# A change to a kernel

A Trainium2 kernel in raw Bass. Each change is traced through the code before it is run; then its result is given, and at the end why.

## The inputs

From the reference program:

~~~python
kernel_name = 'mk_metaformer_d1_conv_nchw96_r2_35d614'
~~~

The reference program's inputs, by name, type and shape:

~~~text
x: float32 [4, 48, 128, 128]
L0_conv_w_pc: float32 [12, 12, 3, 3]
L0_conv_w_in: float32 [254, 48, 1, 1]
L0_conv_fft_w: float32 [254, 1, 1, 8, 5]
L0_conv_w_out: float32 [48, 127, 1, 1]
L0_ffn_W1: float32 [192, 48]
L0_ffn_b1: float32 [192]
L0_ffn_W2: float32 [48, 192]
L0_ffn_b2: float32 [48]
~~~

## The kernel

This version passes the check below. Parts that the changes do not touch are left out, as marked.

~~~python
from contextlib import ExitStack
import numpy as np
import concourse.bass as bass
from concourse import mybir
F32 = mybir.dt.float32
F16 = mybir.dt.float16
F8 = mybir.dt.float8e5
ALU = mybir.AluOpType
ACT = mybir.ActivationFunctionType
AX_X = mybir.AxisListType.X
BATCH, CH, H, W = 4, 48, 128, 128
CC = CH // 4
HID2 = 2 * int(CH * 2.66)
HID = HID2 // 2
FF = 4 * CH
PATCH = 8
NF = PATCH * PATCH
# ... lines 18 to 23 left out
HALF = 64
SPAN = HALF + CH
XSPAN = 2 * CH
TSPAN = SPAN + 1
PW = W + 2
PR = H + 2
PLANE = BATCH * PR * PW
SROW = 2 * PATCH
CG = SROW // 2
# ... lines 33 to 36 left out
KSPAN = HALF + KC
KP = 2 * 3 * CC
def transform_constants():
# ... lines 40 to 65 left out
    return f32(fwd.reshape(PX, 2 * NF)), f32(inv.reshape(2 * NF, PX)), f32(sel), np.eye(128, dtype=np.float32)
def metaformer_kernel(nc, x, w_pc, w_in, fft_w, w_out, w1, b1, w2, b2, fwd_d, inv_d, sel_d, eye_d, out):
    with ExitStack() as ctx:
        def sb(name, shape, dt=F32):
            return ctx.enter_context(nc.sbuf_tensor(name, shape, dt))
        def sem(name):
            return ctx.enter_context(nc.semaphore(name))
        eye = sb("eye", [128, 128])
# ... lines 74 to 80 left out
        raw_w2 = sb("raw_w2", [CH, FF])
        raw_pc = sb("raw_pc", [KP, 3, CC])
        raw_b = sb("raw_b", [128, 3])
        b8 = sb("b8", [128, 3], F8)
        bq = sb("bq", [128, 3])
        win32 = sb("win32", [KC, HID2])
        win = sb("win", [128, 2, HID2], F16)
        wt32 = sb("wt32", [40, HID2])
        freq_w = sb("freq_w", [2 * NF, 2, HID2])
        wout = sb("wout", [HID, HALF])
        pc32 = sb("pc32", [KP, 3, CC])
        wpc = sb("wpc", [KP, 3, 32], F16)
        l1 = sb("l1", [128, 3, 128], F8)
        l1h = sb("l1h", [128, 3, 128], F16)
        eye8 = sb("eye8", [128, 128], F8)
        l2 = sb("l2", [128, 3, 128], F8)
# ... lines 97 to 109 left out
        cx = sb("cx", [CC * CG, 2, 2 * W])
        crm = sb("crm", [CC * CG, 2, 2, 2 * W])
        cz = sb("cz", [CC * CG, 2 * W])
        cz16 = sb("cz16", [CC * CG, 2, 2, 2, PW], F16)
        taps = sb("taps", [KP, SROW * PW], F16)
# ... lines 115 to 131 left out
        bank = [ctx.enter_context(nc.psum_tensor(f"misc{i}", [128, 512], F32)) for i in range(4)]
        mixp = [ctx.enter_context(nc.psum_tensor(f"mixp{i}", [128, 512], F32)) for i in range(2)]
        inva = ctx.enter_context(nc.psum_tensor("inva", [128, 512], F32))
        invb = ctx.enter_context(nc.psum_tensor("invb", [128, 512], F32))
        rm_d = nc.dram_tensor("rm_scratch", [2, 2, SROW, W], F32).ap()
        cz_d = nc.dram_tensor("cz_scratch", [2, CC, BATCH * PR, PW], F16).ap()
        eye_in = sem("eye_in")
        const_in = sem("const_in")
        bias_in = sem("bias_in")
# ... lines 141 to 147 left out
        cz_out = [sem(f"cz_out{p}") for p in range(2)]
        col_in = sem("col_in")
        out_stored = sem("out_stored")
        wT = sem("wT")
# ... lines 152 to 163 left out
        xord_ready = sem("xord_ready")
# ... lines 165 to 169 left out
        rmT_ready = sem("rmT_ready")
        tpix_ready = sem("tpix_ready")
        q16_ready = sem("q16_ready")
        hid16_ready = sem("hid16_ready")
        hid8_ready = sem("hid8_ready")
        y16_ready = sem("y16_ready")
        row_zeroed = sem("row_zeroed")
        small_set = sem("small_set")
        zeroed = sem("zeroed")
# ... lines 179 to 184 stand in the diff
        mr_ready = sem("mr_ready")
        lo_ready = sem("lo_ready")
        gmix_ready = sem("gmix_ready")
        h_ready = sem("h_ready")
        tch_ready = sem("tch_ready")
        mean2 = sem("mean2")
        stat2 = sem("stat2")
        qpix_ready = sem("qpix_ready")
        relu_ready = sem("relu_ready")
# ... lines 194 to 202 left out
        cz_ready = sem("cz_ready")
# ... lines 204 to 212 left out
        def upto(count, most=None):
            if not isinstance(count, int):
                return count
            return max(count if most is None else min(count, most), 0)
        FIRST, LAST = 8, STEPS - 8
        DRAIN = STEPS + 3
        OLDER, OLD, NEW = STEPS - 3, STEPS - 2, STEPS - 1
        UNROLL = 8
        def live(t, behind):
            u, c = t
            return (not isinstance(u, int)) or 0 <= c - behind < STEPS
        def at(t, behind):
            u, c = t
            return c - behind if isinstance(u, int) else UNROLL * u + (c - behind)
        def nth(t, behind):
            u, c = t
            return (c - behind) // 2 if isinstance(u, int) else UNROLL // 2 * u + (c - behind) // 2
        def ring(t, behind, size=2):
            return (t[1] - behind) % size
        def run(eng, step, setup=None, first=None):
# ... lines 233 to 238 left out
            for t in range(LAST, DRAIN):
                step((0, t))
        def image(n):
            return n // SPI
        halves = lambda t: t.rearrange("p i (j c) -> p (i j) c", j=2)
        channels = lambda b: b[:].rearrange("p (i c) -> p i c", c=HALF)[:, :, 0:CH]
        tiles = lambda t: t.rearrange("p (r i w) -> p i r w", r=PATCH, w=TW)
        by_step = lambda d: d.rearrange("b c (s j r) w -> b s j c (r w)", s=SPI, j=2)
        xv, ov = by_step(x), by_step(out)
# ... lines 248 to 253 stand in the diff
                n = at(t, behind)
                for j in range(2):
                    sp.dma_start(xin[CH * j:CH * j + CH, ring(t, behind), :],
                                 xv[image(n), n % SPI, j]).then_inc(x_in[ring(t, behind)], 16)
            def load_cx(t, behind):
                n = at(t, behind)
                sp.dma_start(cx[:, ring(t, behind)], x_rows[image(n), n % SPI, 0:CC])\
                  .then_inc(cx_in[ring(t, behind)], 16)
            def load_res(t, behind):
                n = at(t, behind)
                for j in range(2):
                    sp.dma_start(xres[HALF * j:HALF * j + CH, ring(t, behind), :],
                                 xv[image(n), n % SPI, j]).then_inc(xres_in[ring(t, behind)], 16)
            sp.dma_start(eye[:], eye_d).then_inc(eye_in, 16)
            load_x((0, 0), 0)
            load_cx((0, 0), 0)
            load_x((0, 0), -1)
# ... lines 271 to 275 left out
            sp.dma_start(raw_out[:], w_out.rearrange("o c a b -> o (c a b)")).then_inc(const_in, 16)
            sp.dma_start(raw_w1[:], w1.rearrange("(g p) c -> p g c", g=2)).then_inc(const_in, 16)
            sp.dma_start(raw_w2[:], w2).then_inc(const_in, 16)
            for dst, src in ((sel, sel_d), (fwd, fwd_d), (inv, inv_d)):
                sp.dma_start(dst[:], src).then_inc(const_in, 16)
            def setup():
                sp.wait_ge(zeroed, 1)
                with nc.allow_non_contiguous_dma(reason="small weights, once"):
                    for part in range(2):
# ... lines 285 to 290 stand in the diff
                sp.wait_ge(rm_in[ring(t, 0)], upto(32 * nth(t, 0)))
                sp.sem_inc(sp_held, 1)
                for kind in range(2):
                    for j in range(2):
                        q = (kind * 2 + j) * PAIRS
                        dst = rm_d[ring(t, 0), kind, j * PATCH:(j + 1) * PATCH]
                        sp.dma_start(dst.rearrange("r (i w) -> i r w", w=TW),
                                     rm_t[q:q + PAIRS, :].rearrange("i (r w) -> i r w", w=TW))\
                          .then_inc(rm_out, 16)
            def rows_in(t):
                a = at(t, 0)
                if isinstance(a, int) and a == 1:
                    sp.wait_ge(rm_out1, 64)
                else:
                    sp.wait_ge(rm_out, upto(64 * max(a, 1)))
                sp.wait_ge(csub, upto(a - 1))
                sp.sem_inc(sp_held, 1)
                for kind in range(2):
                    src = rm_d[ring(t, 0), kind].rearrange("(g q) w -> g (q w)", g=CG)
                    sp.dma_start(crm[:, ring(t, 0), kind, :], src.unsqueeze(0).to_broadcast([CC, CG, 2 * W]))\
                      .then_inc(rm_in[ring(t, 0)], 16)
# ... lines 312 to 318 stand in the diff
                if live(t, 3):
                    sp.wait_ge(tch_ready, upto(2 * (n - 1)))
                    sp.sem_inc(sp_held, 1)
                    load_res(t, 3)
# ... lines 323 to 328 stand in the diff
                    load_cx(t, 0)
                if early:
                    rows_in(t)
# ... lines 332 to 342 stand in the diff
                        sp.wait_ge(pads_out, 16 * 4)
                    for ahead in range(2):
                        sp.wait_ge(cz_out[ring(t, 2 - ahead)], upto(32 * (nth(t, 2 - ahead) + 1), 16 * STEPS))
                    sp.sem_inc(sp_held, 1)
                    sp.wait_ge(stream_done, upto(c))
                    sp.sem_inc(sp_held, 1)
                    src = bass.AP(cz_d.tensor, rows16(c) * PW, [[PLANE, 2 * CC], [PW, 3], [1, SROW * PW]])
                    sp.dma_start(taps[:], src).then_inc(col_in, 16)
                if live(t, 6):
                    sp.wait_ge(out_ready, upto(l + 1))
                    sp.sem_inc(sp_held, 1)
                    for j in range(2):
                        sp.dma_start(ov[image(l), l % SPI, j], ob[HALF * j:HALF * j + CH, :])\
                          .then_inc(out_stored, 16)
# ... lines 357 to 362 stand in the diff
                for j in range(2):
                    sp.dma_start(ov[image(l), l % SPI, j], done[HALF * j:HALF * j + CH, :]).then_inc(out_stored, 16)
            sp.wait_ge(out_stored, 32 * (STEPS + 1))
            for p in range(2):
                sp.wait_ge(cz_out[p], 16 * STEPS)
            sp.wait_ge(rm_out, 64 * (STEPS - 1))
            sp.wait_ge(rm_out1, 64)
        @block.tensor
        def _(pe):
            def setup():
                pe.wait_ge(const_in, 16 * (9 + 6))
                for g in range(2):
                    pe.transpose(inva[0:KC, g * HID:(g + 1) * HID], raw_in[:, g, :], eye[0:HID, 0:HID])
                    pe.transpose(inva[0:40, HID2 + g * HID:HID2 + (g + 1) * HID], raw_fft[:, g, :], eye[0:HID, 0:HID])
                pe.transpose(invb[0:HID, 0:CH], raw_out[:], eye[0:CH, 0:CH])
                for g in range(2):
                    pe.transpose(invb[0:CH, 64 + g * 96:64 + (g + 1) * 96], raw_w1[:, g, :], eye[0:96, 0:96])
                pe.transpose(mixp[0][0:128, 0:CH], raw_w2[:, 0:128], eye[0:CH, 0:CH])
                pe.transpose(mixp[0][0:64, 64:64 + CH], raw_w2[:, 128:FF], eye[0:CH, 0:CH]).then_inc(wT, 1)
                pe.wait_ge(wT_out, 1)
                pe.matmul(mixp[1][:, 0:HID2], sel[:], wt32[:], start=True, stop=True).then_inc(wT, 1)
            def mix(t, s):
                n = at(t, 3)
                if isinstance(t[0], int) and n == 0:
# ... lines 387 to 391 left out
                pair = bank if s == 1 else mixp
                for e in range(2):
                    for zpart, wpart in ((zh, 0), (zl, 0), (zh, 1), (zl, 1)):
                        for q in range(2):
                            r0 = HALF * q
                            mm = pe.matmul(pair[q][:, e * HID2:(e + 1) * HID2],
# ... lines 398 to 402 left out
            def inverse(t, behind, s, between=None):
# ... lines 404 to 413 left out
                for q in range(4):
                    mm = pe.matmul(invb[0:HID, q * PX:(q + 1) * PX], gmix[:, s % 2, q, HID:HID2], inv[:],
                                   start=True, stop=True, skip_group_check=True)
                mm.then_inc(inv_done, 1)
            def project(t, half, dst):
                m = at(t, 4)
                pe.wait_ge(h_ready, upto(4 * m + 2 * half + 2))
                for j in range(2):
                    mm = pe.matmul(dst[HALF * j:HALF * j + HALF, :], wout[:], hbuf[:, half, j, :, :],
                                   start=True, stop=True, skip_group_check=True)
                mm.then_inc(proj_done, 1)
            def stream(t):
                a, c, n, m = (at(t, d) for d in (0, 2, 3, 4))
                if isinstance(t[0], int) and c == 0:
                    pe.wait_ge(set_done, 1)
# ... lines 429 to 432 left out
                if live(t, 0) and not (isinstance(t[0], int) and a == 0):
# ... lines 434 to 438 left out
                        w0 = 2 * TW * g + dx
                        src = rows[:, :, w0:w0 + 2 * TW].rearrange("p r (i w) -> p i r w", w=TW)
                        mm = pe.matmul(bank[3][32 * g:32 * g + 32, :], wpc[:, dx, :], src,
                                       start=(dx == 0), stop=(dx == 2), skip_group_check=True)
                mm.then_inc(stream_done, 1)
            def convolve(t):
                c = at(t, 2)
                pe.wait_ge(convs_ready, upto(c + 1))
# ... lines 447 to 456 stand in the diff
                pe.wait_ge(mr_ready, upto(a + 1))
                pe.wait_ge(mr_half, upto(a + 1))
                if isinstance(t[0], int):
                    pe.wait_ge(lo_ready, upto(2 * n + 2))
                pe.wait_ge(rmT_ready, upto(a))
                pe.wait_ge(tsq_ready, upto(2 * m + 2))
                pe.transpose(bank[3][0:32, 0:128], rm[:].rearrange("p a j i -> p (a j i)"), eye[:])\
                  .then_inc(rmT_done, 1)
            def hidden(t, c, g, dst):
                r0, r1 = ((0, CH), (HALF, SPAN), (0, SPAN))[g]
                pe.matmul(dst[:], l1h[r0:r1, g, :], q16[r0:r1, 4 * c:4 * c + 4, :], start=True, stop=True,
                          skip_group_check=True).then_inc(hid_done, 1)
            def second_layer(t):
                n, l = at(t, 3), at(t, 6)
                pair = mixp
# ... lines 472 to 474 left out
                for c in range(2):
                    for g in range(2):
                        r0 = HALF * g
                        pe.matmul(pair[c][r0:r0 + HALF, :], l2[:, g, r0:r0 + HALF], hid8[:, 3 * c + g, :],
                                  start=True, stop=False, skip_group_check=True)
                for c in range(2):
# ... lines 481 to 483 left out
                    for r0 in (0, HALF):
                        mm = pe.matmul(pair[c][r0:r0 + HALF, :], l2[:, 2, r0:r0 + HALF], hid8[:, 3 * c + 2, :],
                                       start=False, stop=True, skip_group_check=True)
                    mm.then_inc(y_done, 1)
            def turn_tokens(t):
                a, n, k, l = (at(t, d) for d in (0, 3, 5, 6))
                peeled = not FIRST <= t[1] < LAST
                pe.wait_ge(qpix_ready, upto(k + 1))
                pe.wait_ge(gmix_ready, upto(8 * n + 4, 8 * STEPS))
                if peeled:
# ... lines 494 to 500 left out
            def turn_rest(t):
                m = at(t, 4)
                pe.wait_ge(tch_ready, upto(2 * m + 2))
                for i in range(PAIRS):
                    mm = pe.transpose(bank[2 + i // 4][:, (i % 4) * 128:(i % 4) * 128 + TSPAN],
                                      tch[0:TSPAN, ring(t, 4, 4), i, :], eye[0:TSPAN, 0:TSPAN])
                    if i % 4 == 3:
                        mm.then_inc(tT_done, 1)
            def drain():
                def project_half(half, dst):
                    for j in range(2):
                        mm = pe.matmul(dst[HALF * j:HALF * j + HALF, :], wout[:], hbuf[:, half, j, :, :],
                                       start=True, stop=True, skip_group_check=True)
                    mm.then_inc(proj_done, 1)
                def turn_rest_half(half, dst):
                    pe.wait_ge(tch_ready, 2 * NEW + half + 1)
                    for i in range(4):
                        mm = pe.transpose(dst[:, i * 128:i * 128 + TSPAN], tch[0:TSPAN, NEW % 4, 4 * half + i, :],
                                          eye[0:TSPAN, 0:TSPAN])
                    mm.then_inc(tT_done, 1)
                def turn_tokens_half(half, dst):
                    for i in range(4):
                        mm = pe.matmul(dst[:, i * PX:(i + 1) * PX], qpix[:, 4 * half + i, :], eye8[:],
                                       start=True, stop=True, skip_group_check=True)
                    mm.then_inc(qT_done, 1)
                def first_layer(k, c, dst):
                    pe.wait_ge(q16_ready, 2 * k + c + 1)
                    for g in range(3):
                        hidden(t, c, g, dst[g])
                def second_layer_half(c, dst):
                    for g in range(2):
                        r0 = HALF * g
                        pe.matmul(dst[r0:r0 + HALF, :], l2[:, g, r0:r0 + HALF], hid8[:, 3 * c + g, :],
                                  start=True, stop=False, skip_group_check=True)
                    for r0 in (0, HALF):
                        mm = pe.matmul(dst[r0:r0 + HALF, :], l2[:, 2, r0:r0 + HALF], hid8[:, 3 * c + 2, :],
# ... lines 537 to 542 left out
                def between():
                    pe.wait_ge(hid8_ready, 6 * OLDER + 3)
                    second_layer_half(0, mixp[0])
# ... lines 546 to 552 left out
                project_half(1, mixp[1])
                pe.wait_ge(hid8_ready, 6 * OLD)
                pe.wait_ge(y16_ready, 2 * OLDER + 1)
                second_layer_half(1, mixp[0])
                pe.wait_ge(tpix_ready, 2 * NEW + 1)
                pe.wait_ge(tsq_ready, 2 * NEW + 1)
                first_layer(OLD, 0, (bank[0], bank[2], invb))
# ... lines 560 to 562 left out
                first_layer(OLD, 1, (bank[1], inva, mixp[1]))
# ... lines 564 to 570 left out
                first_layer(NEW, 0, (bank[2], invb, bank[3]))
# ... lines 572 to 574 left out
                second_layer_half(0, mixp[0])
# ... lines 576 to 579 left out
                first_layer(NEW, 1, (bank[0], mixp[1], bank[1]))
# ... lines 581 to 591 left out
                second_layer_half(1, invb)
            def step(t):
                a, n, m, k, l = (at(t, d) for d in (0, 3, 4, 5, 6))
                peeled = not FIRST <= t[1] < LAST
                if peeled:
# ... lines 597 to 606 left out
                if live(t, 0):
                    if not peeled:
                        pe.wait_ge(hid16_ready, upto(6 * l + 5))
                    if peeled and a == 0:
                        pe.wait_ge(eye_in, 16)
                    pe.wait_ge(xord_ready, upto(a + 1))
                    for i in range(PAIRS):
                        mm = pe.transpose(bank[i // 4][:, (i % 4) * 128:(i % 4) * 128 + XSPAN],
                                          xord[:, i * PX:(i + 1) * PX], eye[0:XSPAN, 0:XSPAN])
                        if i % 4 == 3:
                            mm.then_inc(xT_done, 1)
                    if peeled and a == 1:
                        rows(t, 1)
                if live(t, 3):
                    if not peeled:
                        pe.wait_ge(rmT_ready, upto(a))
                    pe.wait_ge(conv_read, upto(n + 1))
                    pe.wait_ge(zpix_ready, upto(n + 1))
                    for i in range(PAIRS):
                        if i == 4:
                            pe.wait_ge(xsq_ready, upto(2 * a + 1, 2 * STEPS))
                        mm = pe.matmul(bank[(3, 0)[i // 4]][0:KSPAN, (i % 4) * PX:(i % 4 + 1) * PX],
                                       zpix[:, ring(t, 3), i, 0:KSPAN], fwd[:], start=True, stop=True,
                                       skip_group_check=True)
                        if i % 4 == 3:
                            mm.then_inc(coef_done, 1)
# ... lines 633 to 640 stand in the diff
                    mix(t, 1)
                if live(t, 4):
                    pe.wait_ge(lo_ready, upto(2 * n + 1, 2 * STEPS))
                    project(t, 0, bank[3])
                    pe.wait_ge(hid16_ready, upto(6 * l + 6))
                    project(t, 1, bank[2])
                if live(t, 6):
                    second_layer(t)
                if live(t, 3):
                    inverse(t, 3, 0)
                if live(t, 5):
                    turn_tokens(t)
                if live(t, 4):
                    turn_rest(t)
                if live(t, 3):
                    pe.wait_ge(y16_ready, upto(2 * l + 2))
# ... lines 657 to 662 stand in the diff
                    hidden(t, 0, 2, bank[2])
                turn = live(t, 0) and not (peeled and a == 0)
                if live(t, 3):
# ... lines 666 to 675 stand in the diff
                        keep_busy(2)
                if live(t, 3):
                    mix(t, 3)
                if live(t, 5):
                    pe.wait_ge(hid16_ready, upto(6 * k + 2))
                    hidden(t, 1, 0, bank[0])
                    hidden(t, 1, 1, bank[1])
                    pe.wait_ge(hid16_ready, upto(6 * k + 3))
                    hidden(t, 1, 2, bank[2])
                if live(t, 2):
                    convolve(t)
                    if peeled and a == 2:
                        keep_busy(3)
# ... lines 689 to 693 left out
        def _(act):
# ... lines 695 to 699 left out
            def accumulators(t, c, groups):
                k = at(t, 5)
                for g in groups:
                    act.wait_ge(hid_done, upto(6 * k + 3 * c + g + 1))
                    act.wait_ge(hid8_ready, upto(6 * (k - 1) + 3 * c + g + 1))
                    act.activation(hid16[:, 3 * c + g, :], bank[g][:], ACT.Copy).then_inc(hid16_ready, 1)
            def activations(k, c, groups):
                for g in groups:
# ... lines 708 to 711 left out
                    act.activation(hid8[:, 3 * c + g, :], hid16[:, 3 * c + g, :], ACT.Copy, saturate=False)\
                       .then_inc(hid8_ready, 1)
            def rows(t, behind):
                a = at(t, behind)
                second = isinstance(a, int) and a == 1
# ... lines 717 to 719 left out
                act.activation((rm_t1 if second else rm_t)[:], bank[3][0:32, 0:128], ACT.Copy).then_inc(rmT_ready, 1)
            def rows_out(t, behind):
                a = at(t, behind)
                act.wait_ge(rmT_ready, upto(a + 1))
                rows_of, sent = (rm_t1, rm_out1) if a == 1 else (rm_t, rm_out)
                for kind in range(2):
                    for j in range(2):
                        q = (kind * 2 + j) * PAIRS
                        dst = rm_d[ring(t, behind), kind, j * PATCH:(j + 1) * PATCH]
# ... lines 729 to 743 stand in the diff
                act.wait_ge(xT_done, upto(2 * a))
                act.activation(xord[:].rearrange("p (i r w) -> p i r w", r=PATCH, w=TW),
                                tiles(xin[:, ring(t, behind), :]), ACT.Copy).then_inc(xord_ready, 1)
            act.wait_ge(row_zeroed, 1)
            for part in range(2):
                for r in (0, PR - 1):
                    images = cz_d[part].rearrange("c (b r) w -> c b r w", b=BATCH)
                    act.dma_start(images[:, :, r, :], zero_row[0:CC, :].unsqueeze(1).to_broadcast([CC, BATCH, PW]))\
                      .then_inc(pads_out, 16)
            order_x((0, 0), 0)
            def tokens(t):
                k = at(t, 5)
                for q in range(2):
                    act.wait_ge(qT_done, upto(2 * k + q + 1))
                    act.wait_ge(hid_done, upto(6 * k))
                    act.activation(q16[:, 4 * q:4 * q + 4, :].rearrange("p i c -> p (i c)"),
                                   bank[q][0:SPAN, :], ACT.Copy)\
                       .then_inc(q16_ready, 1)
            def rest(t):
                m = at(t, 4)
                for q in range(2):
# ... lines 765 to 769 left out
                    act.activation(tpix[:, 4 * q:4 * q + 4, 0:TSPAN], src, ACT.Copy).then_inc(tpix_ready, 1)
# ... lines 771 to 774 left out
            def sums(t, halves_of):
                l = at(t, 6)
                pair = mixp
                act.wait_ge(out_ready, upto(l))
                for q in halves_of:
                    act.wait_ge(y_done, upto(2 * l + q + 1))
                    act.activation(y16[:, 4 * q:4 * q + 4, :].rearrange("p i c -> p (i c)"),
                                   pair[q][0:SPAN, :], ACT.Copy).then_inc(y16_ready, 1)
            def drain():
                def convert(k, c, g, tile=None):
                    act.wait_ge(relu_ready, 6 * k + 3 * c + g + 1)
                    act.wait_ge(y_done, 2 * (k - 1) + c + 1)
                    act.activation(hid8[:, 3 * c + g, :], hid16[:, 3 * c + g, :], ACT.Copy, saturate=False)\
                       .then_inc(hid8_ready, 1)
                def rest_half(half, src):
# ... lines 790 to 794 left out
                    act.activation(tpix[:, 4 * half:4 * half + 4, 0:TSPAN],
                                   src[:].rearrange("p (i c) -> p i c", c=128)[:, :, 0:TSPAN],
                                   ACT.Copy).then_inc(tpix_ready, 1)
                    act.activation(tsq[:, 8 * half:8 * half + 8, :], channels(src), ACT.Square).then_inc(tsq_ready, 1)
                def tokens_half(k, half, src):
                    act.wait_ge(qT_done, 2 * k + half + 1)
                    act.wait_ge(hid_done, 6 * (k - 1) + 3 * half + 3)
                    act.activation(q16[:, 4 * half:4 * half + 4, :].rearrange("p i c -> p (i c)"),
                                   src[0:SPAN, :], ACT.Copy).then_inc(q16_ready, 1)
                def accumulate(k, c, g, src, converted):
                    act.wait_ge(hid_done, 6 * k + 3 * c + g + 1)
                    act.wait_ge(hid8_ready, converted)
                    act.activation(hid16[:, 3 * c + g, :], src[:], ACT.Copy).then_inc(hid16_ready, 1)
                def sum_half(l, c, src, dst):
                    act.wait_ge(y_done, 2 * l + c + 1)
                    act.activation(dst[0:SPAN, 4 * c:4 * c + 4, :].rearrange("p i c -> p (i c)"),
                                   src[0:SPAN, :], ACT.Copy).then_inc(y16_ready, 1)
# ... lines 812 to 818 left out
                sum_half(OLDER, 0, mixp[0], y16)
# ... lines 820 to 822 left out
                sum_half(OLDER, 1, mixp[0], y16)
# ... lines 824 to 832 left out
                accumulate(NEW, 0, 1, invb, 6 * OLD + 2)
# ... lines 834 to 837 left out
                sum_half(OLD, 0, mixp[0], y16)
                convert(NEW, 0, 0)
                accumulate(NEW, 1, 0, bank[0], 6 * OLD + 3)
                accumulate(NEW, 1, 1, mixp[1], 6 * OLD + 4)
# ... lines 842 to 845 left out
                sum_half(NEW, 1, invb, zh)
                for half in range(2):
                    act.wait_ge(late_out, half + 1)
                    c0 = HALF * half
                    for j in range(2):
                        act.dma_start(ov[image(NEW), NEW % SPI, j].rearrange("c (r w) -> c r w", w=W)[:, :, c0:c0 + HALF],
                                      xres[HALF * j:HALF * j + CH, 0, :].rearrange("c (r w) -> c r w", w=W)[:, :, c0:c0 + HALF])\
                           .then_inc(out_stored, 16)
            def step(t):
                a, n, m, k, l = (at(t, d) for d in (0, 3, 4, 5, 6))
                filling = isinstance(t[0], int) and t[1] < 3
                if live(t, 0):
                    for q in range(2):
                        act.wait_ge(xT_done, upto(2 * a + q + 1))
                        if q == 0:
                            act.wait_ge(xcen_ready, upto(a - 1))
                            act.wait_ge(sum1, upto(a - 1))
                        src = bank[q][:].rearrange("p (i c) -> p i c", c=128)[:, :, 0:XSPAN]
                        act.activation(xpix[:, ring(t, 0), 4 * q:4 * q + 4, :], src, ACT.Copy).then_inc(xpix_ready, 1)
# ... lines 865 to 870 stand in the diff
                        act.wait_ge(coef_done, upto(2 * n + q + 1))
                        act.activation(zh[0:KSPAN, 4 * q:4 * q + 4, :].rearrange("p i c -> p (i c)"),
                                       bank[(3, 0)[q]][0:KSPAN, :], ACT.Copy).then_inc(hi_ready, 1)
                if live(t, 4):
                    gelu(t, 4, 3)
                if live(t, 6):
                    activations(l, 0, range(3))
                    activations(l, 1, range(3))
                if live(t, 6):
                    sums(t, range(2))
                if filling and t[1] == 1:
                    rows(t, 1)
# ... lines 883 to 889 stand in the diff
                    order_x(t, -1)
                if live(t, 3):
                    gelu(t, 3, 0)
                if live(t, 5):
                    tokens(t)
                if live(t, 4):
                    rest(t)
                if live(t, 5):
                    accumulators(t, 0, (0,))
                if live(t, 0) and not filling:
# ... lines 900 to 904 left out
                if live(t, 2):
                    c = at(t, 2)
                    act.wait_ge(stream_done, upto(c + 1))
                    act.activation(convs[:].rearrange("p u x -> p (u x)"), bank[3][:], ACT.Copy)\
# ... lines 909 to 911 left out
                if live(t, 2):
                    act.wait_ge(conv_done, upto(c + 1))
                    dst = halves(zpix[:, ring(t, 2)])[:, :, 0:2 * CC].rearrange("p (g u) c -> p g u c", u=4)
                    src = bank[3][:].rearrange("p (u g c) -> p g u c", u=4, g=4)[:, :, :, 0:2 * CC]
                    act.activation(dst, src, ACT.Copy, scale=1.0 / SCALE).then_inc(conv_read, 1)
                if live(t, 3):
                    gelu(t, 3, 2)
            def setup():
                act.wait_ge(zeroed, 1)
# ... lines 921 to 923 left out
        def _(dve):
            dve.memset(zero_row[:], 0.0).then_inc(row_zeroed, 1)
            dve.memset(neg_half[:], -0.5).then_inc(set_dve, 1)
            dve.memset(rm[:], 0.0).then_inc(set_dve, 1)
            dve.wait_ge(set_dve, 2)
            dve.sem_inc(small_set, 1)
            for tile in (raw_b, cz16, xres, zpix, qpix, win, wout, l1, l2, wpc):
                dve.memset(tile[:], 0.0).then_inc(set_dve, 1)
            dve.wait_ge(set_dve, 12)
            dve.sem_inc(zeroed, 1)
            def setup():
                dve.wait_ge(wT, 1)
                dve.tensor_copy(wt32[:], inva[0:40, HID2:2 * HID2]).then_inc(wT_out, 1)
                dve.tensor_scalar(win32[:], inva[0:KC, 0:HID2], SCALE, None, ALU.mult).then_inc(set_dve, 1)
# ... lines 938 to 973 stand in the diff
                dve.wait_ge(rm_in[1], 32)
                dve.wait_ge(cz_ready, 1)
                dve.tensor_tensor(cz[:], cx[:, 1], crm[:, 1, 0], ALU.mult).then_inc(cmul, 1)
                dve.wait_ge(cmul, 2)
                dve.tensor_tensor(cz[:], cz[:], crm[:, 1, 1], ALU.subtract).then_inc(csub, 1)
                dve.wait_ge(csub, 2)
                dve.tensor_copy(cz16[:, 1, 0, :, 1:1 + W], czr).then_inc(chi, 1)
                dve.wait_ge(chi, 2)
                dve.tensor_tensor(cz16[:, 1, 1, :, 1:1 + W], czr, cz16[:, 1, 0, :, 1:1 + W],
                                  ALU.subtract).then_inc(cz_ready, 1)
# ... lines 984 to 990 left out
            def weigh(t, s):
                n = at(t, 3)
                pair = bank if s == 1 else mixp
                dve.wait_ge(inv_done, upto(8 * n + 2 * s - 2))
                for q in range(2):
                    dve.wait_ge(mix_done, upto(8 * n + 2 * s + q + 1))
                    dve.tensor_tensor(gmix[:, s % 2, 2 * q:2 * q + 2, 0:HID2],
                                      pair[q][:, 0:2 * HID2].rearrange("p (e c) -> p e c", e=2),
                                      freq_w[:], ALU.mult).then_inc(gmix_ready, 1)
            def gate(t, behind, s):
# ... lines 1001 to 1005 left out
                dve.tensor_tensor(hbuf[:, s // 2, :, 2 * e:2 * e + 2, :],
                                  gact[:, s % 2].rearrange("p (j i c) -> p j i c", j=2, i=2),
                                  invb[0:HID, :].rearrange("p (j i c) -> p j i c", j=2, i=2),
                                  ALU.mult).then_inc(h_ready, 1)
            def residual(t, half):
# ... lines 1011 to 1015 left out
                dst = tch[:, ring(t, 4, 4), 4 * half:4 * half + 4, :].rearrange("p i x -> p (i x)")
                dve.tensor_tensor(split(dst), split(bank[(3, 2)[half]][:]),
# ... lines 1018 to 1032 left out
            def scale_tokens(t):
# ... lines 1034 to 1039 left out
                dve.tensor_tensor(halves(qpix)[:, :, 0:CH], tcen[:], rstd, ALU.mult, saturate=False)\
# ... lines 1041 to 1062 left out
            def drain():
                t = (0, DRAIN)
                def residual_half(half, src):
# ... lines 1066 to 1069 left out
                    dst = tch[:, NEW % 4, 4 * half:4 * half + 4, :].rearrange("p i x -> p (i x)")
                    dve.tensor_tensor(split(dst), split(src[:]),
                                      tiles(xres[:, NEW % 2, :])[:, 4 * half:4 * half + 4],
                                      ALU.add).then_inc(tch_ready, 1)
                def norm_half(half):
# ... lines 1075 to 1085 left out
                    if half == 0:
                        residual_half(1, mixp[1])
# ... lines 1088 to 1092 left out
                def scale_half(half):
# ... lines 1094 to 1099 left out
                    dve.tensor_tensor(halves(qpix)[:, o:o + 8, 0:CH], tcen[:, o:o + 8, :], rstd, ALU.mult,
                                      saturate=False).then_inc(qpix_ready, 1)
                def accumulate(k, c, src, sem_of, count):
                    dve.wait_ge(hid_done, 6 * k + 3 * c + 3)
                    dve.wait_ge(sem_of, count)
                    dve.tensor_copy(hid16[:, 3 * c + 2, :], src[:]).then_inc(late_hid16, 1)
                def relu_part(k, c, part):
                    if part == 0:
# ... lines 1108 to 1110 left out
                    g, size = ((0, 2), (2, 1))[part]
                    buf = hid16[:, 3 * c + g:3 * c + g + size, :]
                    dve.tensor_scalar(buf, buf, bq[:, part:part + 1], 0.0, ALU.add, ALU.max).then_inc(relu_ready, size)
                def convert(k, c, g):
                    dve.wait_ge(relu_ready, 6 * k + 3 * c + g + 1)
                    dve.wait_ge(y_done, 2 * (k - 1) + c + 1)
                    dve.tensor_copy(hid8[:, 3 * c + g, :], hid16[:, 3 * c + g, :], saturate=False).then_inc(late_hid8, 1)
                def bias_half(l, c, buf):
                    dve.wait_ge(y16_ready, 2 * l + c + 1)
                    part = buf[0:SPAN, 4 * c:4 * c + 4, :]
                    dve.tensor_scalar(part, part, bq[0:SPAN, 2:3], None, ALU.add).then_inc(yb_ready, 1)
# ... lines 1122 to 1132 left out
                accumulate(OLD, 0, invb, hid8_ready, 6 * OLDER + 3)
# ... lines 1134 to 1139 left out
                accumulate(OLD, 1, mixp[1], hid8_ready, 6 * OLDER + 6)
# ... lines 1141 to 1160 left out
            def step(t):
# ... lines 1162 to 1165 left out
                    dve.wait_ge(pow1, upto(a - 7))
                    dve.wait_ge(zpix_ready, upto(a - 7))
                    dve.wait_ge(xpix_ready, upto(2 * a + 2))
                    dve.tensor_reduce(st1[:, 0, :], halves(xpix[:, ring(t, 0)])[:, :, 0:CH], AX_X, ALU.add).then_inc(sum1, 1)
                if live(t, 3):
                    low_parts(t, 0)
                    low_parts(t, 1)
                if live(t, 0):
                    dve.wait_ge(sum1, upto(a + 1))
# ... lines 1175 to 1180 stand in the diff
                if live(t, 0):
                    dve.wait_ge(xsq_ready, upto(2 * a + 2))
                    dve.tensor_reduce(st1[:, 1, :], xsq[:], AX_X, ALU.add).then_inc(stat1, 1)
                    dve.wait_ge(mean1, upto(a + 1))
                    dve.scalar_tensor_tensor(out=st1[:, 3, :], in0=st1[:, 2, :], scalar=-1.0, in1=st1[:, 2, :],
                                             op0=ALU.mult, op1=ALU.mult).then_inc(stat1, 1)
                    dve.wait_ge(stat1, upto(4 * a + 2))
                    dve.scalar_tensor_tensor(out=st1[:, 4, :], in0=st1[:, 1, :], scalar=1.0 / CH, in1=st1[:, 3, :],
                                             op0=ALU.mult, op1=ALU.add).then_inc(stat1, 1)
                if live(t, 0):
                    dve.wait_ge(stat1, upto(4 * a + 3))
# ... lines 1192 to 1197 stand in the diff
                    weigh(t, 1)
                if live(t, 5):
                    scale_tokens(t)
                if live(t, 4):
                    residual(t, 0)
                    residual(t, 1)
                if live(t, 0) and not (isinstance(a, int) and a == 0):
                    rows(t, 0)
                if live(t, 6):
# ... lines 1207 to 1211 left out
                if live(t, 4):
                    second_norm(t)
                if live(t, 5):
                    relu(t, 0)
                if live(t, 3):
                    gate(t, 3, 1)
                if live(t, 3):
                    weigh(t, 3)
                if live(t, 5):
# ... lines 1221 to 1226 stand in the diff
        def _(pool):
            def convolved_channels(t):
                z = at(t, 1)
                czr = cz[:].rearrange("p (q w) -> p q w", w=W)
                pool.wait_ge(cx_in[ring(t, 1)], upto(16 * (nth(t, 1) + 1)))
                pool.wait_ge(rm_in[ring(t, 1)], upto(32 * (nth(t, 1) + 1)))
                pool.wait_ge(cz_ready, upto(z))
                pool.tensor_tensor(cz[:], cx[:, ring(t, 1)], crm[:, ring(t, 1), 0], ALU.mult).then_inc(cmul, 1)
                pool.wait_ge(cmul, upto(z + 1))
                pool.tensor_tensor(cz[:], cz[:], crm[:, ring(t, 1), 1], ALU.subtract).then_inc(csub, 1)
                pool.wait_ge(csub, upto(z + 1))
                pool.wait_ge(cz_out[ring(t, 1)], upto(32 * nth(t, 1)))
                pool.sem_inc(pool_held, 1)
                pool.tensor_copy(cz16[:, ring(t, 1), 0, :, 1:1 + W], czr).then_inc(chi, 1)
                pool.wait_ge(chi, upto(z + 1))
                pool.tensor_tensor(cz16[:, ring(t, 1), 1, :, 1:1 + W], czr, cz16[:, ring(t, 1), 0, :, 1:1 + W],
                                   ALU.subtract).then_inc(cz_ready, 1)
# ... lines 1244 to 1258 left out
            def step(t):
                a, n, m, k, l = (at(t, d) for d in (0, 3, 4, 5, 6))
                filling = isinstance(t[0], int) and t[1] < 2
                if not filling and live(t, 1) and not (isinstance(a, int) and a == 2):
# ... lines 1263 to 1273 left out
                if filling and a == 1:
                    centre(t, 1)
                if live(t, 0) and not (filling and a == 0):
# ... lines 1277 to 1285 left out
                if filling and live(t, 1):
# ... lines 1287 to 1298 left out
            def drain():
# ... lines 1300 to 1311 left out
                def output_half(l, c, dst):
                    pool.wait_ge(yb_ready, OLDER + 2 * (l - OLDER) + c + 1)
                    pool.tensor_tensor(tiles(dst)[:, 4 * c:4 * c + 4],
# ... lines 1315 to 1328 left out
            def setup():
                pool.wait_ge(zeroed, 1)
# ... lines 1331 to 1350 left out
~~~

## The check

Each version is built for the chip and then run in the instruction-level simulator with its race detector on. The run must end, and the outputs must be finite and agree with the reference within bounds. A version can fail by a data race, a semaphore race, a deadlock, NaN or inf, wrong values, a read of memory that it has not written, or a refusal by the build. The simulator fills memory that was never written with NaN and refuses most reads of bytes that still belong to an earlier tile.

## Change 1, to the kernel above

~~~diff
--- before.py
+++ after.py
@@ -179,6 +179,7 @@
         set_dve = sem("set_dve")
         wT_out = sem("wT_out")
         set_done = sem("set_done")
+        set_act = sem("set_act")
         sum1 = sem("sum1")
         mean1 = sem("mean1")
         stat1 = sem("stat1")
@@ -248,6 +249,11 @@
         x_rows = x.rearrange("b c (s g q) w -> b s c g (q w)", s=SPI, g=CG)
         def rows16(n):
             return n * SROW + image(n) * 2
+        def store_channels(eng, t, part):
+            dst = cz_d[part, :, bass.ds(rows16(at(t, 1)) + 1, SROW), :]
+            eng.dma_start(dst.rearrange("c (g q) w -> c g (q w)", g=CG),
+                          cz16[:, ring(t, 1), part].rearrange("p q w -> p (q w)"))\
+               .then_inc(cz_out[ring(t, 1)], 16)
         @block.sync
         def _(sp):
             def load_x(t, behind):
@@ -285,6 +291,14 @@
                         for dx in range(3):
                             sp.dma_start(raw_pc[part * 3 * CC:(part + 1) * 3 * CC, dx, :],
                                          w_pc[:, :, :, dx].rearrange("o i dy -> (i dy) o")).then_inc(const_in, 16)
+            def biases():
+                with nc.allow_non_contiguous_dma(reason="small weights, once"):
+                    sp.dma_start(raw_b[:, 0:1], b1[0:128].rearrange("(p o) -> p o", o=1)).then_inc(bias_in, 16)
+                    for j in range(2):
+                        sp.dma_start(raw_b[HALF * j:HALF * j + HALF, 1:2],
+                                      b1[128:FF].rearrange("(p o) -> p o", o=1)).then_inc(bias_in, 16)
+                        sp.dma_start(raw_b[HALF * j:HALF * j + CH, 2:3],
+                                      b2.rearrange("(p o) -> p o", o=1)).then_inc(bias_in, 16)
             def rows_out(t):
                 a = at(t, 0)
                 sp.wait_ge(rmT_ready, upto(a + 1))
@@ -312,7 +326,7 @@
             def step(t):
                 a, n, m, k, l = (at(t, d) for d in (0, 3, 4, 5, 6))
                 early = isinstance(t[0], int) and t[1] < 2
-                if live(t, -1) and not (isinstance(t[0], int) and t[1] == 0):
+                if live(t, -1) and not early:
                     sp.wait_ge(xord_ready, upto(a))
                     sp.sem_inc(sp_held, 1)
                     load_x(t, -1)
@@ -323,6 +337,8 @@
                 if early:
                     if a == 0:
                         setup()
+                        sp.wait_ge(xord_ready, 1)
+                        load_x(t, -2)
                 if live(t, 0) and not early:
                     sp.wait_ge(cmul, upto(a - 1))
                     sp.sem_inc(sp_held, 1)
@@ -332,11 +348,8 @@
                 if live(t, 1):
                     sp.wait_ge(cz_ready, upto(a))
                     sp.sem_inc(sp_held, 1)
-                    for part in range(2):
-                        dst = cz_d[part, :, bass.ds(rows16(at(t, 1)) + 1, SROW), :]
-                        sp.dma_start(dst.rearrange("c (g q) w -> c g (q w)", g=CG),
-                                     cz16[:, ring(t, 1), part].rearrange("p q w -> p (q w)"))\
-                          .then_inc(cz_out[ring(t, 1)], 16)
+                    for part in range(2 if not (isinstance(a, int) and a == 2) else 1):
+                        store_channels(sp, t, part)
                 if live(t, 2):
                     c = at(t, 2)
                     if isinstance(c, int) and c == 0:
@@ -357,6 +370,8 @@
                 if live(t, 0) and not early:
                     rows_out(t)
                     rows_in(t)
+                if isinstance(a, int) and a == 2:
+                    biases()
             run(sp, step)
             for l, done in ((OLDER, ob[:]), (OLD, xres[:, 1, :])):
                 sp.wait_ge(out_ready, OLDER + 2 * (l - OLDER) + 2)
@@ -447,10 +462,9 @@
                 for u in range(4):
                     mm = pe.transpose(bank[3][:, u * 128:(u + 1) * 128], convs[:, u, :], eye[:])
                 mm.then_inc(conv_done, 1)
-            def keep_busy(count, dst=mixp[0]):
-                pe.wait_ge(set_done, 1)
+            def keep_busy(count):
                 for i in range(count):
-                    pe.matmul(dst[:, (i % 4) * 128:(i % 4 + 1) * 128], eye[:], eye[:], start=True, stop=True,
+                    pe.matmul(bank[2][:, (i % 4) * 128:(i % 4 + 1) * 128], eye[:], eye[:], start=True, stop=True,
                               skip_group_check=True)
             def rows(t, behind):
                 a, n, m = (at(t, d) for d in (behind, 3, 4))
@@ -633,8 +647,10 @@
                 if live(t, 4):
                     inverse(t, 4, 3)
                 if peeled and a == 3:
-                    keep_busy(6, bank[2])
-                if live(t, 3):
+                    keep_busy(6)
+                if live(t, 3):
+                    if peeled and a == 3:
+                        pe.wait_ge(set_act, 10)
                     mix(t, 0)
                     pe.wait_ge(lo_ready, upto(2 * n + 2, 2 * STEPS))
                     pe.wait_ge(xsq_ready, upto(2 * a + 2, 2 * STEPS))
@@ -657,6 +673,8 @@
                     mix(t, 2)
                 if live(t, 5):
                     pe.wait_ge(q16_ready, upto(2 * k + 2))
+                    if peeled and a == 5:
+                        pe.wait_ge(set_done, 2)
                     hidden(t, 0, 0, bank[0])
                     hidden(t, 0, 1, bank[1])
                     pe.wait_ge(tsq_ready, upto(2 * m + 1, 2 * STEPS))
@@ -666,10 +684,10 @@
                     inverse(t, 3, 1, (lambda: rows(t, 0)) if turn else None)
                 elif turn:
                     if a == 2:
-                        keep_busy(20)
+                        keep_busy(24)
                     rows(t, 0)
                     if a == 2:
-                        keep_busy(8)
+                        keep_busy(10)
                 if live(t, 2):
                     stream(t)
                     if peeled and a == 2:
@@ -729,15 +747,19 @@
                         act.dma_start(dst.rearrange("r (i w) -> i r w", w=TW),
                                       rows_of[q:q + PAIRS, :].rearrange("i (r w) -> i r w", w=TW))\
                            .then_inc(sent, 16)
-            def biases():
-                act.wait_ge(zeroed, 1)
-                with nc.allow_non_contiguous_dma(reason="small weights, once"):
-                    act.dma_start(raw_b[:, 0:1], b1[0:128].rearrange("(p o) -> p o", o=1)).then_inc(bias_in, 16)
-                    for j in range(2):
-                        act.dma_start(raw_b[HALF * j:HALF * j + HALF, 1:2],
-                                      b1[128:FF].rearrange("(p o) -> p o", o=1)).then_inc(bias_in, 16)
-                        act.dma_start(raw_b[HALF * j:HALF * j + CH, 2:3],
-                                      b2.rearrange("(p o) -> p o", o=1)).then_inc(bias_in, 16)
+            def layers():
+                act.wait_ge(wT, 1)
+                act.wait_ge(set_dve, 12 + 4)
+                for j in range(2):
+                    p0 = HALF * j
+                    for dst, part in ((l1[p0:p0 + CH, j, :], invb[0:CH, 64:64 + 128]),
+                                      (l1[p0:p0 + CH, 2, p0:p0 + HALF], invb[0:CH, 64 + 128:64 + FF]),
+                                      (l2[:, j, p0:p0 + CH], mixp[0][:, 0:CH]),
+                                      (l2[p0:p0 + HALF, 2, p0:p0 + CH], mixp[0][0:HALF, 64:64 + CH])):
+                        act.activation(dst, part, ACT.Copy, saturate=False).then_inc(set_act, 1)
+                act.wait_ge(wT, 2)
+                for e in range(2):
+                    act.activation(freq_w[:, e, :], mixp[1][:, 0:HID2], ACT.Copy).then_inc(set_act, 1)
             def order_x(t, behind):
                 a = at(t, behind)
                 act.wait_ge(x_in[ring(t, behind)], upto(32 * (nth(t, behind) + 1)))
@@ -865,6 +887,10 @@
                         act.wait_ge(stat1, upto(4 * a))
                         act.sem_inc(act_held, 1)
                         act.activation(xsq[:, 8 * q:8 * q + 8, :].rearrange("p (i j) c -> p i (j c)", j=2), src, ACT.Square).then_inc(xsq_ready, 1)
+                if filling and t[1] == 2:
+                    layers()
+                    act.wait_ge(cz_ready, 2)
+                    store_channels(act, t, 1)
                 if live(t, 3):
                     act.wait_ge(mix_done, upto(8 * n))
                     for q in range(2):
@@ -883,7 +909,6 @@
                     rows_out(t, 1)
                     rows(t, 0)
                     rows_out(t, 0)
-                    biases()
                 if filling and t[1] > 1:
                     rows(t, 0)
                 if live(t, -1):
@@ -938,36 +963,26 @@
                 dve.tensor_scalar(pc32[:], raw_pc[:], SCALE, None, ALU.mult).then_inc(set_dve, 1)
                 dve.tensor_copy(wout[:, 0:CH], invb[0:HID, 0:CH]).then_inc(set_dve, 1)
                 dve.tensor_reduce(wout[:, CH:CH + 1], invb[0:HID, 0:CH], AX_X, ALU.add).then_inc(set_dve, 1)
-                for j in range(2):
-                    p0 = HALF * j
-                    dve.tensor_copy(l1[p0:p0 + CH, j, :], invb[0:CH, 64:64 + 128], saturate=False).then_inc(set_dve, 1)
-                    dve.tensor_copy(l1[p0:p0 + CH, 2, p0:p0 + HALF], invb[0:CH, 64 + 128:64 + FF], saturate=False)\
-                       .then_inc(set_dve, 1)
-                    dve.tensor_copy(l2[:, j, p0:p0 + CH], mixp[0][:, 0:CH], saturate=False).then_inc(set_dve, 1)
-                    dve.tensor_copy(l2[p0:p0 + HALF, 2, p0:p0 + CH], mixp[0][0:HALF, 64:64 + CH], saturate=False)\
-                       .then_inc(set_dve, 1)
-                dve.wait_ge(wT, 2)
-                for e in range(2):
-                    dve.tensor_copy(freq_w[:, e, :], mixp[1][:, 0:HID2]).then_inc(set_dve, 1)
-                dve.wait_ge(set_dve, 12 + 14)
-                dve.tensor_copy(l1h[:], l1[:]).then_inc(set_dve, 1)
                 dve.wait_ge(eye_in, 16)
                 dve.tensor_copy(eye8[:], eye[:], saturate=False).then_inc(set_dve, 1)
+                dve.wait_ge(set_dve, 12 + 5)
                 for base in (0, HALF):
                     dve.tensor_copy(win[base:base + KC, 0, :], win32[:]).then_inc(set_dve, 1)
                 dve.tensor_copy(wpc[:, :, 0:CC], pc32[:]).then_inc(set_dve, 1)
-                dve.wait_ge(set_dve, 12 + 19)
+                dve.wait_ge(set_dve, 12 + 8)
                 dve.tensor_tensor(win[0:KC, 1, :], win32[:], win[0:KC, 0, :], ALU.subtract).then_inc(set_dve, 1)
                 dve.tensor_tensor(wpc[:, :, CC:2 * CC], pc32[:], wpc[:, :, 0:CC], ALU.subtract).then_inc(set_dve, 1)
-                dve.wait_ge(set_dve, 12 + 21)
+                dve.wait_ge(set_dve, 12 + 10)
                 dve.tensor_copy(win[HALF:HALF + KC, 1, :], win[0:KC, 1, :]).then_inc(set_done, 1)
                 dve.wait_ge(set_done, 1)
-                second_channels()
+            def late_setup():
                 dve.wait_ge(bias_in, 16 * 5)
                 dve.tensor_copy(b8[:], raw_b[:], saturate=False).then_inc(set_dve, 1)
-                dve.wait_ge(set_dve, 12 + 22)
+                dve.wait_ge(set_dve, 12 + 11)
                 dve.tensor_copy(bq[:], b8[:]).then_inc(set_dve, 1)
-                dve.wait_ge(set_dve, 12 + 23)
+                dve.wait_ge(set_act, 10)
+                dve.tensor_copy(l1h[:], l1[:]).then_inc(set_done, 1)
+                dve.wait_ge(set_dve, 12 + 12)
             def second_channels():
                 czr = cz[:].rearrange("p (q w) -> p q w", w=W)
                 dve.wait_ge(cx_in[1], 16)
@@ -1175,6 +1190,7 @@
                     dve.tensor_scalar(st1[:, 2, :], st1[:, 0, :], 1.0 / CH, None, ALU.mult).then_inc(mean1, 1)
                 first_mix = isinstance(a, int) and a == 3
                 if first_mix:
+                    dve.wait_ge(set_act, 10)
                     weigh(t, 0)
                 if live(t, 4):
                     gate(t, 4, 3)
@@ -1192,6 +1208,8 @@
                     dve.tensor_scalar(st1[:, 5, :], st1[:, 4, :], 1e-6, None, ALU.add).then_inc(stat1, 1)
                 if isinstance(a, int) and a == 1:
                     rows(t, 1)
+                if isinstance(a, int) and a == 2:
+                    second_channels()
                 if live(t, 3) and not first_mix:
                     weigh(t, 0)
                 if live(t, 3):
@@ -1221,6 +1239,8 @@
                     relu(t, 1)
                 if live(t, 3):
                     gate(t, 3, 2)
+                if isinstance(a, int) and a == 4:
+                    late_setup()
             run(dve, step, setup, 2)
             drain()
         @block.gpsimd
~~~

### Trace

1. Hunks, in order.
- New semaphore `set_act`.
- New helper `store_channels(eng, t, part)`: `cz16` to `cz_d`, incrementing `cz_out[ring]`.
- `biases` moves to SP (`raw_b`, `bias_in`).
- SP `load_x(t, -1)` now needs `not early`; `load_x(t, -2)` is added at a=0 behind `xord_ready` 1.
- SP stores only part 0 when a=2 and calls `biases()` at the end of that step.
- `keep_busy` loses its `set_done` wait and always writes `bank[2]`, with counts 24 and 10.
- PE gains `set_act` 10 before the first `mix(t, 0)` and `set_done` 2 before the first `hidden`.
- ACT gets `layers()` (`l1`, `l2`, `freq_w`), called at t=2 and followed by a store of part 1. ACT loses `biases`.
- DVE setup is shortened, `late_setup` runs at the end of a=4, `second_channels` moves into step a=2, and `weigh` gets a `set_act` wait.

2. x loads. n=0 and n=1 are issued up front. n=2 now comes at SP step 0 into slot (0+2)%2=0, after `sp.wait_ge(xord_ready, 1)`, so ACT has finished reading x0 from that slot. Step 1 loads nothing. Step 2 loads n=3 into slot 1 after `xord_ready` 2. Step 3 loads n=4 after 3. `x_in[0]` reaches 32, then 64, as `order_x` expects with `32 * (nth + 1)`. Could SP block here? `xord_ready` 1 comes from `order_x((0, 0), 0)`, which needs only x0, `row_zeroed` and `xT_done` 0. No block.

3. `set_dve` counts. Two small memsets and ten tiles give 12. Setup adds win32, pc32, wout and the wout sum, making 16, and eye8 makes 17; the wait is 12+5. Two win copies and wpc make 20; the wait is 12+8. Two residual parts make 22; the wait is 12+10. Then `late_setup` makes b8 23 (wait 12+11) and bq 24 (wait 12+12). Every wait covers the full count at its place. The old waits 14, 19, 21, 22 and 23 fit the old list in the same way.

4. `layers()` in ACT. It waits `wT` 1 (all setup transposes done) and `set_dve` 16. The latter means that the DVE reads of `invb` for wout and its sum are complete, so no ACT/DVE collision on `invb` remains. It also covers the memsets of `l1` and `l2`. `set_act` gets 2×4 increments and then 2, which is 10. `freq_w` is copied from `mixp[1]` after `wT` 2, the sel matmul. Shapes: `invb[0:48, 192:256]` is 64 columns into `p0:p0+64`; `mixp[0][0:64, 64:112]` is 48 columns into `l2[..., p0:p0+48]`. Partition starts are 0 and 64. ScalarE may read PSUM and write SBUF by the Trainium skill's PSUM page, and fp8 output with `saturate=False` is already used for `hid8`.

5. Does PE overwrite these banks during the ACT reads? After its setup, PE at step 2 writes banks 0 and 1 (transposes), 3 (rows, stream, convolve) and now 2 (`keep_busy`). The old default `mixp[0]` would have met the ACT reads, but the new body names `bank[2]`. At a=3, coefficients use banks 3 and 0, and then `pe.wait_ge(set_act, 10)` stands before `mix(t, 0)`, the first writer of `mixp`. `inverse(t, 3, 0)`, the first later writer of `invb`, follows it. `set_act` 10 also implies `set_dve` 16, hence the win32 read of `inva` is done. `wT` 2 required `wT_out`, so the wt32 read is done too.

6. `bank[2]` under `keep_busy`: is anyone reading it? Its printed readers need `live(t, 4)` or later, such as the residual and hidden accumulators. At a=2 and a=3 only PE touches it, in queue order. `eye` was awaited by `eye_in` 16 at a=0. The dropped `set_done` wait leaves `stream` with its own `pe.wait_ge(set_done, 1)` at c=0, before `wpc` and everything after it.

7. Readers of moved constants. `freq_w` is first read in `weigh(t, 0)` at a=3, behind `dve.wait_ge(set_act, 10)`. `l1h` is written at the end of DVE a=4 after `set_act` 10 and raises `set_done` to 2; PE waits for 2 at a=5 before `hidden(t, 0, 0, bank[0])`. `l2` is first read at t=6, after PE's own `set_act` wait. `eye8` precedes the first `set_done`. `bq` is first used by `relu` at t=5, after the wait 12+12. `set_done` is raised only by DVE, in order, with `dve.wait_ge(set_done, 1)` between, so no increment can be mistaken.

8. Biases. SP had `zeroed` at step 0, so the `raw_b` memset precedes the loads. There are 1+4=5 DMAs, and `bias_in` 80 is met only by all of them. DVE waits on it at the end of a=4, long after SP step 2 in dependency terms.

9. `cz_out[1]` now has two issuers for z=1. SP puts 16 and ACT puts 16. Can a wait for 32 be met by other increments? The next ones come from z=3, whose pool copy waits `cz_out[1]` ≥ 32 × nth(4,1) = 32 × 1, then raises `cz_ready`, and only then does SP store. So 32 means both first DMAs landed, as the Trainium skill's DMA page requires of a completion count. Final total: 16×STEPS per slot, unchanged. ACT reads `cz16[:, 1, 1]` after `act.wait_ge(cz_ready, 2)`, the increment of the very write. The two destinations differ in `part`.

10. Order cycle at step 2. SP needs `cz_ready` 2, then `cz_out[1]` ≥ 32 before taps, which needs ACT's store. ACT reaches the store after xpix/xsq(2) and `layers()`. Those need PE transposes of x2, `wT`, and DVE setup run before DVE step 2 (`run(dve, step, setup, 2)`). x2 was loaded at SP step 0. `cz_ready` 2 needs DVE step 2: `xpix_ready` 6 and `xsq_ready` 6, both raised before `layers()`, and `rm_in[1]` 32 from SP step 1, which rests on `rm_out1` sent in ACT step 1. `cz_ready` 1 comes from pool t=1. Nothing on that path waits for SP taps.

11. Does PE block instead? PE rows(2) need `mr_ready` 3 from DVE `rows(t, 0)`, placed after `second_channels()`, which is free by step 10. PE `stream` needs taps, after ACT's store; ACT's own `rows(t, 0)` comes after the store. The place where PE setup is issued is left out, but DVE setup waits `wT` and PE rows(2) need DVE step 2, so a working base has it earlier. No cycle.

12. `second_channels` buffers. Pool z=2 waits `cz_ready` 2 before touching `cz`, and SP refills cx slot 1 at step 3 only after `cmul` 2. crm slot 1 waits `csub` 2. Both are raised inside `second_channels`, so its later position only delays them.

13. PE waiting `set_done` 2 at a=5: `late_setup` needs DVE step 4 to finish. Its printed last part, `gate(t, 3, 2)`, belongs to image step n=1, while the s=3 remainder is taken in step 5 by `gate(t, 4, 3)`. The wait in PE step 5 therefore holds back nothing that `late_setup` needs, as far as the printed lines show.

14. No fault was found. The riskiest new access is ACT's reading of `mixp` and `invb` in step 2 against PE; it is closed by `pe.wait_ge(set_act, 10)` and by `keep_busy` going to `bank[2]`. Next is the split `cz_out[1]` count, closed by the pool wait before z=3. The remaining doubt lies in left-out lines of `run` and in any `keep_busy` or constant use there. The forecast is a pass.

Verdict before the run: it passes the check (chance of passing: 87 in 100).

### Result

The version passed the check. It also gave the right result on a Trainium2 chip.

## Why change 1 passed

A near version failed with a data race:

~~~text
PsumBankConflict: PSUM bank conflict (core 0): Activation READ(invb) and the earlier DVE READ(invb) both use PSUM bank 7, partitions 0-31, and nothing orders them: the earlier instruction is DVE instruction #32 and engine Activation is only synchronized with DVE instructions through #28.
Prior Instruction I-11597 : DVE TensorReduce out=[dt.float32@wout_set+48:[[64, 127], [1, 1]]] in=[dt.float32@invb_set:[[512, 127], [1, 48]]] op=AluOpType.add axis=AxisListType.X  update:S[set_dve]++1
[cut]
~~~

From that version to this one:

~~~diff
--- before.py
+++ after.py
@@ -750,4 +750,5 @@
             def layers():
                 act.wait_ge(wT, 1)
+                act.wait_ge(set_dve, 12 + 4)
                 for j in range(2):
                     p0 = HALF * j
~~~

The place most likely to break was ACT's takeover of the weight copies. `layers()` reads `invb` while DVE setup still has two reads of the same bank: the `tensor_copy` and the `tensor_reduce` into `wout`. `act.wait_ge(wT, 1)` orders ACT only behind the PE transposes.

`act.wait_ge(set_dve, 12 + 4)` orders it behind DVE. Twelve memsets plus `win32`, `pc32`, the `wout` copy and the `wout` sum make exactly 16, so the value is met only when the reduce has finished.

The near version lacked that line alone. Its message names the pair: an Activation READ of `invb` against DVE instruction #32, the `TensorReduce` from `invb_set` that increments `set_dve`, in bank 7, partitions 0-31, with ACT synchronized only through #28. Both accesses are reads and still conflict. The message states this, and the Trainium skill's PSUM page agrees: two different engines must be kept apart per bank and 32-partition quadrant, reads against reads included. In the old code these copies stood in DVE's own queue, so one engine made all of the reads.

The later PE writes to `mixp` and `invb` stay behind `pe.wait_ge(set_act, 10)`; eight layer copies plus two `freq_w` copies give 10. `keep_busy` now writes `bank[2]`.

The trace in hindsight. The forecast was right. Steps 3 and 4 decided it: step 3 counted `set_dve` to 16 and step 4 tied that value to the DVE reads of `invb`, the pair in the near version's message. Step 14 named PE against ACT as the riskiest access; the near run shows a fault in the ACT against DVE pair, which step 4 had closed. Steps 10 and 11 leaned on left-out lines of `run`, of the pool's filling step and of PE's setup placement; "a working base has it earlier" is an inference. Step 13 also rested on printed lines only. The pass settles the doubts about a cycle at steps 2 and 5 for the simulator, and the right chip result stands beside it.

To carry over. When PSUM evacuation moves from one engine to another, list the reads of that bank that stay on the old engine and check that each is ordered with the moved reads, one way or the other (here the moved reads wait for the last of the setup reads of `invb`, by an exact count), since two reads of one bank and quadrant by different engines also conflict when nothing orders them.
